# Attention pipeline: the SP queue's row loads split into a dims part and a decayed-lines part, issued earlier and with a different set of waits

A Trainium2 kernel in raw Bass, reviewed for correctness before it was run.

## The reference

~~~python
import numpy as np
import jax
import jax.numpy as jnp
def _softmax(x, axis=-1):
    return jax.nn.softmax(x, axis=axis)
def _gelu(x):
    return jax.nn.gelu(x, approximate=True)
def _silu(x):
    return jax.nn.silu(x)
def _sigmoid(x):
    return jax.nn.sigmoid(x)
def _layernorm(x, axis=-1, eps=1e-05):
    m = jnp.mean(x, axis=axis, keepdims=True)
    v = jnp.var(x, axis=axis, keepdims=True)
    return (x - m) / jnp.sqrt(v + eps)
def _scatter_add(tgt, idx, src, axis=0):
    return tgt.at[idx].add(src)
def _segment_sum(src, seg, n):
    return jax.ops.segment_sum(src, seg, n)
kernel_name = 'mk_adaln_d1_jaxref_r8_604416'
def setup_inputs(seed: int=0):
    np.random.seed(seed)
    _w = jnp.asarray
    def _L0_attn_setup():
        import jax, jax.numpy as jnp
        import numpy as np
        _J6 = jnp.array([[0, 0, 0, 0, 0, 1], [0, 0, 0, 0, -1, 0], [0, 0, 0, 1, 0, 0], [0, 0, 1, 0, 0, 0], [0, -1, 0, 0, 0, 0], [1, 0, 0, 0, 0, 0]], dtype=jnp.float32)
        _PI = jnp.array([0, 0, 0, 1, 1, 2])
        _PJ = jnp.array([1, 2, 3, 2, 3, 3])
        def exterior(p1, p2):
            L = p1[..., _PI] * p2[..., _PJ] - p1[..., _PJ] * p2[..., _PI]
            n = jnp.clip(jnp.linalg.norm(L, axis=-1, keepdims=True), 1e-12)
            return L / n
        key = jax.random.key(seed)
        ks = jax.random.split(key, 8)
        B, T, D, H = (2, 256, 128, 16)
        pd = 4
        s = 0.02
        return {'x': jax.random.normal(ks[0], (B, T, D), jnp.float32), 'w_qkv': jax.random.normal(ks[1], (3 * D, D), jnp.float32) * s, 'b_qkv': jnp.zeros((3 * D,), jnp.float32), 'w1_write': jax.random.normal(ks[2], (pd * H, D), jnp.float32) * s, 'w2_write': jax.random.normal(ks[3], (pd * H, D), jnp.float32) * s, 'w1_read': jax.random.normal(ks[4], (pd * H, D), jnp.float32) * s, 'w2_read': jax.random.normal(ks[5], (pd * H, D), jnp.float32) * s, 'w_out': jax.random.normal(ks[6], (D, D), jnp.float32) * s, 'b_out': jnp.zeros((D,), jnp.float32), 'decay_logits': jnp.full((H,), 4.6, jnp.float32), 'bias_scale': jnp.full((H,), 0.1, jnp.float32)}
    _L0_attn_in = _L0_attn_setup()
    def _L0_ffn_setup():
        import jax, jax.numpy as jnp
        import numpy as np
        E = 8
        TOP_K = 2
        D = 128
        H = 2 * D
        key = jax.random.key(seed)
        k0, k1, k2, k3, k4 = jax.random.split(key, 5)
        scale = 0.02
        x = jax.random.normal(k0, (4, 256, D), dtype=jnp.float32)
        Wg = jax.random.normal(k1, (D, E), dtype=jnp.float32) * scale
        W1 = jax.random.normal(k2, (E, D, H), dtype=jnp.float32) * scale
        W2 = jax.random.normal(k3, (E, D, H), dtype=jnp.float32) * scale
        W3 = jax.random.normal(k4, (E, H, D), dtype=jnp.float32) * scale
        return {'x': x, 'Wg': Wg, 'W1': W1, 'W2': W2, 'W3': W3}
    _L0_ffn_in = _L0_ffn_setup()
    _L0_c = _w((lambda *s: np.random.randn(*s).astype(np.float32) * 0.05)(32, 128))
    _L0_wmod = _w((lambda *s: np.random.randn(*s).astype(np.float32) * 0.05)(128, 6 * 128) * 128 ** (-0.5))
    _d = {'L0_attn_x': _L0_attn_in['x'], 'L0_attn_w_qkv': _L0_attn_in['w_qkv'], 'L0_attn_b_qkv': _L0_attn_in['b_qkv'], 'L0_attn_w1_write': _L0_attn_in['w1_write'], 'L0_attn_w2_write': _L0_attn_in['w2_write'], 'L0_attn_w1_read': _L0_attn_in['w1_read'], 'L0_attn_w2_read': _L0_attn_in['w2_read'], 'L0_attn_w_out': _L0_attn_in['w_out'], 'L0_attn_b_out': _L0_attn_in['b_out'], 'L0_attn_decay_logits': _L0_attn_in['decay_logits'], 'L0_attn_bias_scale': _L0_attn_in['bias_scale'], 'L0_ffn_Wg': _L0_ffn_in['Wg'], 'L0_ffn_W1': _L0_ffn_in['W1'], 'L0_ffn_W2': _L0_ffn_in['W2'], 'L0_ffn_W3': _L0_ffn_in['W3'], 'L0_c': _L0_c, 'L0_wmod': _L0_wmod}
    _x0 = _d['L0_attn_x']
    _d['L0_attn_x'] = jax.random.normal(jax.random.fold_in(jax.random.key(seed), 1), (32, 256, 128), dtype=_x0.dtype)
    del _x0
    return _d
def reference(L0_attn_x, L0_attn_w_qkv, L0_attn_b_qkv, L0_attn_w1_write, L0_attn_w2_write, L0_attn_w1_read, L0_attn_w2_read, L0_attn_w_out, L0_attn_b_out, L0_attn_decay_logits, L0_attn_bias_scale, L0_ffn_Wg, L0_ffn_W1, L0_ffn_W2, L0_ffn_W3, L0_c, L0_wmod):
    def _L0_attn_ref(x, w_qkv, b_qkv, w1_write, w2_write, w1_read, w2_read, w_out, b_out, decay_logits, bias_scale):
        import jax, jax.numpy as jnp
        import numpy as np
        _J6 = jnp.array([[0, 0, 0, 0, 0, 1], [0, 0, 0, 0, -1, 0], [0, 0, 0, 1, 0, 0], [0, 0, 1, 0, 0, 0], [0, -1, 0, 0, 0, 0], [1, 0, 0, 0, 0, 0]], dtype=jnp.float32)
        _PI = jnp.array([0, 0, 0, 1, 1, 2])
        _PJ = jnp.array([1, 2, 3, 2, 3, 3])
        def exterior(p1, p2):
            L = p1[..., _PI] * p2[..., _PJ] - p1[..., _PJ] * p2[..., _PI]
            n = jnp.clip(jnp.linalg.norm(L, axis=-1, keepdims=True), 1e-12)
            return L / n
        B, T, D = x.shape
        H = decay_logits.shape[0]
        dh = D // H
        pd = w1_write.shape[0] // H
        scale = dh ** (-0.5)
        qkv = (x @ w_qkv.T + b_qkv).reshape(B, T, 3, H, dh)
        qkv = jnp.transpose(qkv, (2, 0, 3, 1, 4))
        q, k, v = (qkv[0], qkv[1], qkv[2])
        std_logits = jnp.einsum('bhqd,bhkd->bhqk', q, k) * scale
        x_prev = jnp.concatenate([jnp.zeros((B, 1, D), x.dtype), x[:, :-1]], axis=1)
        w1 = (x_prev @ w1_write.T).reshape(B, T, H, pd)
        w2 = (x @ w2_write.T).reshape(B, T, H, pd)
        write_lines = exterior(w1, w2)
        r1 = (x @ w1_read.T).reshape(B, T, H, pd)
        r2 = (x @ w2_read.T).reshape(B, T, H, pd)
        read_lines = exterior(r1, r2)
        J_write = jnp.einsum('bthi,ij->bthj', write_lines, _J6)
        incidence = jnp.einsum('bqhp,bkhp->bhqk', read_lines, J_write)
        decays = jax.nn.sigmoid(decay_logits)
        pos = jnp.arange(T, dtype=x.dtype)
        diffs = pos[:, None] - pos[None, :]
        past = diffs > 0
        diffs_pos = jnp.where(past, diffs, 0.0)
        weights = decays[:, None, None] ** diffs_pos[None] * past[None].astype(x.dtype)
        bias = incidence * weights[None] * bias_scale[None, :, None, None]
        logits = std_logits + bias
        causal_mask = diffs < 0
        logits = jnp.where(causal_mask[None, None], -jnp.inf, logits)
        attn = jax.nn.softmax(logits, axis=-1)
        out = jnp.einsum('bhqk,bhkd->bqhd', attn, v).reshape(B, T, D)
        return out @ w_out.T + b_out
    def _L0_ffn_ref(x, Wg, W1, W2, W3):
        import jax, jax.numpy as jnp
        import numpy as np
        E = 8
        TOP_K = 2
        D = 128
        H = 2 * D
        logits = jnp.einsum('bsd,de->bse', x, Wg)
        top_vals, top_idx = jax.lax.top_k(logits, TOP_K)
        probs = jax.nn.softmax(top_vals, axis=-1)
        onehot = jax.nn.one_hot(top_idx, E, dtype=x.dtype)
        weights = jnp.einsum('bsk,bske->bse', probs, onehot)
        out = jnp.zeros_like(x)
        for e in range(E):
            u = jnp.einsum('bsd,dh->bsh', x, W1[e])
            v = jnp.einsum('bsd,dh->bsh', x, W2[e])
            h = u * jax.nn.sigmoid(u) * v
            y = jnp.einsum('bsh,hd->bsd', h, W3[e])
            out = out + y * weights[..., e][..., None]
        return out
    x = L0_attn_x
    mod = (_silu(L0_c) @ L0_wmod).reshape(L0_c.shape[0], 6, 1, -1)
    sa, ca, ga, sb, cb, gb = (mod[:, 0], mod[:, 1], mod[:, 2], mod[:, 3], mod[:, 4], mod[:, 5])
    ga = (2 * (ga >= 0) - 1) * jnp.maximum(jnp.abs(ga), 0.25)
    gb = (2 * (gb >= 0) - 1) * jnp.maximum(jnp.abs(gb), 0.25)
    h = _layernorm(x, axis=-1) * (1 + ca) + sa
    x = x + ga * _L0_attn_ref(h, L0_attn_w_qkv, L0_attn_b_qkv, L0_attn_w1_write, L0_attn_w2_write, L0_attn_w1_read, L0_attn_w2_read, L0_attn_w_out, L0_attn_b_out, L0_attn_decay_logits, L0_attn_bias_scale)
    h = _layernorm(x, axis=-1) * (1 + cb) + sb
    x = x + gb * _L0_ffn_ref(h, L0_ffn_Wg, L0_ffn_W1, L0_ffn_W2, L0_ffn_W3)
    return x
_drawn_inputs = setup_inputs
def setup_inputs(seed=0):
    import zlib
    import numpy as np
    out = dict(_drawn_inputs(seed))
    spreads = {'L0_attn_b_qkv': (0.0, 0.8),
     'L0_attn_b_out': (0.0, 0.341),
     'L0_attn_decay_logits': (4.599999904632568, 0.6),
     'L0_attn_bias_scale': (0.10000000149011612, 0.6)}
    factors = {'L0_attn_w_qkv': 8.0,
     'L0_attn_w1_write': 8.0,
     'L0_attn_w2_write': 8.0,
     'L0_attn_w1_read': 8.0,
     'L0_attn_w2_read': 8.0,
     'L0_attn_w_out': 7.887,
     'L0_ffn_Wg': 8.0,
     'L0_ffn_W1': 8.0,
     'L0_ffn_W2': 8.0,
     'L0_ffn_W3': 8.0}
    for name, (base, spread) in spreads.items():
        noise = np.random.default_rng([zlib.crc32(name.encode()), seed]).standard_normal(out[name].shape)
        drawn = base * np.exp(spread * noise) if base else spread * noise
        out[name] = jnp.asarray(drawn.astype(out[name].dtype))
    for name, factor in factors.items():
        out[name] = (out[name] * factor).astype(out[name].dtype)
    return out
~~~

## The kernel before

This version passed the check below.

Parts that the change does not touch are left out, as marked.

~~~python
import concourse.bass as bass
from concourse import mybir
from contextlib import ExitStack
fp32 = mybir.dt.float32
f32r = mybir.dt.float32r
bf16 = mybir.dt.bfloat16
i32 = mybir.dt.int32
u32 = mybir.dt.uint32
ALU = mybir.AluOpType
ACT = mybir.ActivationFunctionType
AX = mybir.AxisListType
P = 128
NB, T, D = 32, 256, 128
H, DH, PD = 16, 8, 4
NT = T // P
E, HF = 8, 256
NS, NR = 6, 6
COMP_K = ((0, 3, 0), (3, 2, 1), (5, 1, 2))
COMP_Q = ((0, 3, 0), (3, 2, 0), (5, 1, 0))
CAP = NB * T + P
ROW = D + 2
TILES = 136
RING = 16
XROWS = E * CAP + 8 * P
YROWS = 2 * NB * T + 16 * P
DIMS = NS * DH
LINES = NS * NR
PEAK0 = DIMS + LINES
TOP = PEAK0 + 3
MR = P // 2
INC = MR + LINES
LW = T + P
SCALE = float(DH) ** -0.5
EPS = 1e-5
MASK = -1e30
# ... lines 36 to 44 left out
JOBS = [
    (0, 1, "v", 1, 1), (0, 1, "norm", 3, 0),
    (1, 1, "lines", 3, 0), (1, 1, "head1", -1, 1),
    (2, 1, "max1", 0, 1), (2, 1, "rank", -3, 0),
    (3, 0, "attnT", -1, 1), (3, 1, "kq", 3, 0),
    (4, 1, "out", -1, 1), (4, 1, "norm2", -2, 0),
    (5, 1, "head0", 0, 1), (5, 1, "route", -2, 0),
# ... lines 52 to 54 left out
STATS = {(-4, 2): range(0, 2), **{(-3, p): range(2 + p, 3 + p) for p in range(8)},
         **{(-2, p): range(10 + 2 * p, 12 + 2 * p) for p in range(8)}, **{(-1, p): range(26 + p, 27 + p) for p in range(6)}}
GROUPS = [(0, 2), (2, 10), (10, 26), (26, NB)]
INVERSE = {(-4, 7): 0, (-3, 7): 1, (-2, 7): 2, (-1, 7): 3}
BANK = {name: bank for _, _, name, _, bank in JOBS}
def span(start, count):
    return slice(start, start + count) if isinstance(start, int) else bass.ds(start, count)
def one(batch):
    return span(batch, 1)
def live(batch):
    return not isinstance(batch, int) or 0 <= batch < NB
FILL = {(-3, 0, 1): [("norm", 0)], (-3, 1, 0): [("lines", 0)], (-3, 3, 1): [("kq", 0), ("v", 0)], (-3, 4, 1): [("norm", 1)],
        (-3, 7, 2): [("lineT", 0)],
        (-2, 0, 1): [("lines", 1)], (-2, 3, 1): [("kq", 1), ("v", 1)], (-2, 4, 1): [("norm", 2)], (-2, 7, 2): [("lineT", 1)],
        (-1, 0, 1): [("lines", 2)], (-1, 3, 1): [("kq", 2)], (-1, 4, 1): [("norm", 3)], (-1, 6, 1): [("max0", 0)],
        (-1, 7, 2): [("lineT", 2)]}
def jobs_at(b, p, place):
# ... lines 72 to 76 left out
SERIES = [(name, jb) for b in range(-4, NB + 4) for p in range(8) for place in range(3) for name, jb in jobs_at(b, p, place)]
# ... lines 78 to 85 left out
def build(nc, x, w_qkv, b_qkv, w1_write, w2_write, w1_read, w2_read, w_out, b_out,
          decay_logits, bias_scale, Wg, W1, W2, W3, c, wmod, out):
    with ExitStack() as whole:
        def sb(stack, name, shape, dt=fp32):
            return stack.enter_context(nc.sbuf_tensor(name, shape, dt))
        held = []
        def sem(name):
            held.append(nc.alloc_semaphore(name=name))
# ... lines 94 to 109 left out
        QF = [queries[:, n] for n in range(2)]
# ... lines 111 to 115 left out
        xg = nc.dram_tensor("xg", (XROWS, ROW), fp32).ap()
        yab = nc.dram_tensor("yab", (YROWS, D), fp32).ap()
        dim_rows = [nc.dram_tensor(f"dim_rows{n}", (2, DIMS, H, T), bf16).ap() for n in range(3)]
        line_rows = [nc.dram_tensor(f"line_rows{n}", (2, LINES, H, LW), bf16).ap() for n in range(3)]
        mod_rows = nc.dram_tensor("mod_rows", (NB, D), fp32).ap()
# ... lines 121 to 141 left out
        KT = [a(f"KT{n}", [P, H, T], bf16) for n in range(2)]
        KI = a("KI", [P, H, T], bf16)
        QI = a("QI", [P, H, T], bf16)
        VP = [a(f"VP{n}", [P, NT, H, 32]) for n in range(2)]
# ... lines 146 to 152 left out
def setup(nc, stack, sem, sb, v):
    x, mod, ident = v["x"], v["mod"], v["ident"]
    w_proj, decay = v["w_proj"], v["decay"]
    with stack:
# ... lines 157 to 176 left out
        tA = stack.enter_context(nc.psum_tensor("tA", [P, 512], fp32))
        tB = stack.enter_context(nc.psum_tensor("tB", [P, 512], fp32))
        tC = stack.enter_context(nc.psum_tensor("tC", [P, 512], fp32))
        tD = stack.enter_context(nc.psum_tensor("tD", [P, 512], fp32))
# ... lines 181 to 187 left out
        xd = x.rearrange("b (t p) d -> p (b t) d", p=P)
        def pairs(tile):
            return tile[:].rearrange("p h t -> p (h t)").bitcast(u32).rearrange("p (h t) -> p h t", h=H)
        with nc.Block() as block:
            @block.sync
# ... lines 193 to 207 left out
            def _(pool):
# ... lines 209 to 257 left out
                for m in range(2):
                    step(nc.gpsimd.memset(v["KT"][m][64:96].rearrange("p h t -> p (h t)").bitcast(u32), ones_pair))
                    step(nc.gpsimd.memset(pairs(v["KT"][m])[0:PEAK0, :, P // 2:P], 0))
                    step(nc.gpsimd.memset(v["VP"][m][:], 0.0))
                    step(nc.gpsimd.memset(v["VP"][m][:, :, :, DH:DH + 1], 1.0))
# ... lines 263 to 315 left out
            def _(dve):
# ... lines 317 to 321 left out
                for m in range(2):
                    nc.vector.memset(pairs(v["QF"][m])[0:PEAK0, :, 0:P // 2], 0)
                dve.wait_ge(ld_d, 16)
                step(nc.vector.tensor_scalar(lam2[:], logit[:], -1.0, None, ALU.mult))
# ... lines 326 to 375 left out
def attend(nc, whole, stack, sb, sem, signal, v):
    x_all, mod, ident = v["x_all"], v["mod"], v["ident"]
    run, onesb, trib, xg = v["run"], v["onesb"], v["trib"], v["xg"]
    dim_rows, line_rows = v["dim_rows"], v["line_rows"]
    w_proj, w_outT, bias_kq, decay = v["w_proj"], v["w_outT"], v["bias_kq"], v["decay"]
    causal, identb = v["causal"], v["identb"]
    KT2 = 2 * NT
    with stack.enter_context(ExitStack()):
        a = lambda name, shape, dt=fp32: sb(stack, name, shape, dt)
        KT, QF, KI, QI, VP = v["KT"], v["QF"], v["KI"], v["QI"], v["VP"]
# ... lines 386 to 412 left out
        PT = [a(f"PT{n}", [P, 6 * P]) for n in range(4)]
# ... lines 414 to 425 left out
        ps = lambda name, shape: stack.enter_context(nc.psum_tensor(name, shape, fp32))
# ... lines 427 to 433 left out
        pad_at = a("pad_at", [P, E], i32)
        by_tile = lambda tile: tile[0:1].rearrange("p h t -> p (h t)")[:, 0:TILES * E].rearrange("p (n e) -> p n e", e=E)
        is_past = by_tile(decay)
        past_tiles = by_tile(KI[:].rearrange("p h t -> p (h t)").bitcast(fp32).rearrange("p (h t) -> p h t", h=H))
# ... lines 438 to 448 left out
        outered, crossed, squares, sums, clamped = (signal(n) for n in ("outered", "crossed", "squares", "sums", "clamped"))
        logged, rooted, root_squared, newton_step, line_turn = signal("logged"), signal("rooted"), signal("root_squared"), signal("newton_step", 4), signal("line_turn")
        dim_high, dim_rested, dim_mid, dim_low = (signal(n) for n in ("dim_high", "dim_rested", "dim_mid", "dim_low"))
        line_decayed, line_high, line_rested, line_mid, line_low = (
            signal(n) for n in ("line_decayed", "line_high", "line_rested", "line_mid", "line_low"))
        dims_stored, lines_stored = signal("dims_stored", 16 * 6), signal("lines_stored", 16 * 6)
        rows_loaded = [signal(f"rows_loaded{n}", 64) for n in range(2)]
        lines_loaded = [signal(f"lines_loaded{n}", 32) for n in range(2)]
        pre_ready, maxed = signal("pre_ready", 8), signal("maxed", 8)
        peak_step, peaked = signal("peak_step", 4), signal("peaked", 2)
        peak_split = signal("peak_split", 4)
        peak_loaded = [signal(f"peak_loaded{n}", 16) for n in range(2)]
        inc_ready, weighed = signal("inc_ready", 8), signal("weighed", 8)
        sc_ready, exped, pv_ready = (signal(n, 8) for n in ("sc_ready", "exped", "pv_ready"))
        head_out = signal("head_out", 2)
        recip = signal("recip", 2)
        route_step = signal("route_step", 5)
        gap_exp, probs, hot_added, slots_ready, run_added = (
            signal(n) for n in ("gap_exp", "probs", "hot_added", "slots_ready", "run_added"))
        decay_cut = sem("decay_cut")
        outer_settled = sem("outer_settled")
        numbered, run_half = signal("numbered"), signal("run_half")
        scattered = signal("scattered", 64)
        counted, table_step, pads_known, padded, w_high = (
            sem(n) for n in ("counted", "table_step", "pads_known", "padded", "w_high"))
        flat = cross[:].rearrange("p k x -> p (k x)")
        triple = 3 * H
        cross_first = flat[:, 0:16 * triple].rearrange("p (k x) -> p k x", k=2)[:, :, 0:6 * triple] \
            .rearrange("p k (t x) -> p k t x", t=NT)[:, :, :, 0:triple].rearrange("p k t (r h) -> p k t r h", h=H)
        cross_last = flat[:, triple:13 * triple].rearrange("p (k x) -> p k x", k=2) \
            .rearrange("p k (t x) -> p k t x", t=NT)[:, :, :, 0:triple].rearrange("p k t (r h) -> p k t r h", h=H)
        cross_all = flat[:, 0:14 * triple].rearrange("p (k x) -> p k x", k=2)[:, :, 0:6 * triple] \
            .rearrange("p k (t x) -> p k t x", t=NT)[:, :, :, 0:2 * triple]
        def diagonal(bank_pair, n):
            return bank_pair[:, n, :].rearrange("p (t k) -> p t k", t=2)[:, :, 0:P]
        def seeded(p):
            return sc[:, 1024 * (p % 2):1024 * (p % 2) + 512].rearrange("p (n t k) -> p n t k", n=2, t=NT)
        def across(p):
            return sc[:, 512 + 256 * (p % 2):768 + 256 * (p % 2)].rearrange("p (n k) -> p n k", n=2)
        def from_first(weights, p, n):
            blocks = weights[:].rearrange("p (g k) -> p g k", g=6)
            return blocks[:, 2 * n:5 + n:4 - n, :] if p % 2 == 0 else blocks[:, n:3 + 2 * n:2 + n, :]
        def from_second(weights, p, n):
            blocks = weights[:].rearrange("p (g k) -> p g k", g=6)
            return blocks[:, 2 * n + 1, :] if p % 2 == 0 else blocks[:, 3 + 2 * n, :]
        def outer_products(eng, ops, jb):
            wait(eng, used["lines"], jb)
            wait(eng, crossed, jb - 1)
            settle(eng, outer_settled)
            for n in range(2):
                p1 = lines[:, n].rearrange("p t (i h) -> p t i h", h=H)
                p2 = lines[:, 2 + n].rearrange("p t (j h) -> p t j h", h=H)
                for t in range(NT):
                    last = ops.tensor_tensor(
                        outer[:, NT * n + t].rearrange("p (i j) h -> p i j h", i=PD),
                        p1[:, t].unsqueeze(2).broadcast_to([P, PD, PD, H]), p2[:, t].unsqueeze(1).broadcast_to([P, PD, PD, H]),
                        ALU.mult)
            last.then_inc(outered.sem, 1)
        def crosses(eng, ops, jb):
            wait(eng, outered, jb)
            wait(eng, squares, jb - 1)
            wait(eng, line_turn, jb - 1)
            by_kind = outer[:].rearrange("p (k t) f h -> p k t f h", k=2)
            ops.tensor_tensor(cross_first, by_kind[:, :, :, 1:4, :], by_kind[:, :, :, 4:13:4, :], ALU.subtract)
            for r, (f0, f1) in enumerate(((11, 14), (13, 7), (6, 9))):
                last = ops.tensor_tensor(cross_last[:, :, :, r, :], by_kind[:, :, :, f0, :], by_kind[:, :, :, f1, :], ALU.subtract)
            last.then_inc(crossed.sem, 1)
        def line_values(eng, ops, jb):
            wait(eng, root_squared, jb)
            a0, a1 = newton
            ops.tensor_tensor(a1[:], a0[:], norm_half[:], ALU.mult).then_inc(newton_step.sem, 1)
            wait(eng, newton_step, jb, 1)
            ops.tensor_tensor(a0[:], a1[:], three_halves[:].unsqueeze(2).broadcast_to([P, KT2, H]), ALU.add)\
              .then_inc(newton_step.sem, 1)
            wait(eng, newton_step, jb, 2)
            ops.tensor_tensor(a1[:], a0[:], root[:], ALU.mult).then_inc(newton_step.sem, 1)
            wait(eng, newton_step, jb, 3)
            ops.tensor_tensor(a0[:], a1[:], v["line_scale"][:], ALU.mult).then_inc(newton_step.sem, 1)
            wait(eng, newton_step, jb, 4)
            wait(eng, ready["lineT"], jb - 1)
            ops.tensor_tensor(line_tok[:].rearrange("p (k t) r h -> p k t r h", k=2),
                                    cross_all.rearrange("p k t (r h) -> p k t r h", h=H),
                                    a0[:].rearrange("p (k t) h -> p k t h", k=2).unsqueeze(3).broadcast_to([P, 2, NT, 6, H]), ALU.mult)\
              .then_inc(line_turn.sem, 1)
        def pad(eng, kind, group):
            _, rows = nc.values_load_multi_w_load_instructions(
                pad_at[0:1, group[0]:group[-1] + 1], engines=[kind], min_val=0, max_val=E * CAP - P,
                skip_runtime_bounds_check_because="the rows are worked out from counts on the chip and bounded there")
            for e, row in zip(group, rows):
                eng.dma_start(xg[span(row, P), :], pads[:, e, :]).then_inc(padded, 16)
        with nc.Block() as block:
            @block.sync
            def _(sp):
                def hold(signal, batch, k=None):
                    wait(sp, signal, batch, k)
                    settle(sp, sp_settled)
                def slots(rows):
                    return rows.rearrange("(s r) h t -> (r h) s t", s=NS)
                def spread(dst, parts, kq, done):
                    for s0, count, part in COMP_K if kq == 0 else COMP_Q:
                        src = parts[:, part:part + 1].broadcast_to([parts.shape[0], count, parts.shape[2]]) if kq == 0 else parts[:, 0:count]
                        sp.dma_start(dst[:, s0:s0 + count], src).then_inc(done, 16)
                def store_dims(jb):
                    for half in range(2):
                        hold(rows_loaded[half], jb - 3)
                    hold(dim_low, jb)
                    for kq in range(2):
                        spread(slots(dim_rows[jb % 3][kq]), dim_part[:, :, kq], kq, dims_stored.sem)
                def store_lines(jb):
                    for half in range(2):
                        hold(rows_loaded[half], jb - 3)
                        hold(lines_loaded[half], jb - 3)
                    hold(line_low, jb)
                    for kq in range(2):
                        spread(slots(line_rows[jb % 3][kq]), line_part[:, :, kq * LW:(kq + 1) * LW], kq, lines_stored.sem)
                def load_rows(jb, par, half):
                    hold(dims_stored, jb)
                    hold(lines_stored, jb)
                    hold(sc_ready, jb - 2, 4 * half + 4)
                    hold(pre_ready, jb - 1, 4 * half + 1)
                    heads, done = slice(8 * half, 8 * half + 8), rows_loaded[half].sem
                    for kq, tile in ((0, KT[par]), (1, QF[par])):
                        sp.dma_start(tile[0:DIMS, heads, :], dim_rows[jb % 3][kq, :, heads, :]).then_inc(done, 16)
                        sp.dma_start(tile[DIMS:DIMS + LINES, heads, kq * P:kq * P + P],
                                     line_rows[jb % 3][kq, :, heads, T:LW]).then_inc(done, 16)
                def load_lines(jb, half):
                    hold(lines_stored, jb)
                    hold(inc_ready, jb - 1, 4 * half + 4)
                    heads, done = slice(8 * half, 8 * half + 8), lines_loaded[half].sem
                    for kq, tile in ((0, KI), (1, QI)):
                        sp.dma_start(tile[MR:INC, heads, :], line_rows[jb % 3][kq, :, heads, 0:T]).then_inc(done, 16)
                def load_peaks(jb, par, half):
                    hold(used[f"max{half}"], jb)
                    sp.dma_start(QF[par][PEAK0:TOP, 8 * half:8 * half + 8, :], peakT[half][:]).then_inc(peak_loaded[half].sem, 16)
                def body(b, par):
                    if live(b):
                        load_peaks(b, par, 1)
                    if live(b + 1):
                        load_rows(b + 1, 1 - par, 1)
                        load_lines(b + 1, 0)
                    if live(b + 2):
                        store_lines(b + 2)
                    if live(b + 1):
                        load_peaks(b + 1, 1 - par, 0)
                        load_lines(b + 1, 1)
                    if live(b + 2):
                        load_rows(b + 2, par, 0)
                    if live(b + 3):
                        store_dims(b + 3)
                w_raw = v["w_lo"][:].bitcast(fp32).rearrange("p e (n h) -> p e n h", n=2)
                for n, w in enumerate(("W1", "W2")):
                    sp.dma_start(w_raw[:, :, n, :], v[w].rearrange("e p h -> p e h")).then_inc(v["w_loaded"], 16)
                sp.dma_start(v["w3"][:], v["W3"].rearrange("e (m p) d -> p e m d", p=P)).then_inc(v["w_loaded"], 16)
                sp.wait_ge(v["mod_stored"], 16)
                sp.wait_ge(init, 1)
                iterations(sp, body)
                sp.dma_start(xg[E * CAP:XROWS, :].rearrange("(n p) d -> p n d", p=P), pads[:, 8:16, :]).then_inc(padded, 16)
                sp.wait_ge(pads_known, 1)
                pad(sp, mybir.EngineType.SP, range(0, 4))
                sp.wait_ge(padded, 16 * (E + 1))
            @block.tensor
            def _(pe):
                def incidences(b, p):
                    if p % 4 == 0:
                        wait(pe, lines_loaded[p // 4], b)
                    wait(pe, exped, b, p - 1)
                    for n in range(2):
                        h = 2 * p + n
                        for t in range(NT):
                            blk = slice(t * P, (t + 1) * P)
                            last = nc.tensor.matmul(seeded(p)[:, n, t, :], KI[0:INC, h, blk], QI[0:INC, h, blk],
                                                    start=n == 0 and t == 0, stop=True, skip_group_check=True)
                    last.then_inc(inc_ready.sem, 1)
                def scores(b, par, p):
                    wait(pe, weighed, b, p + 1)
                    wait(pe, exped, b, p)
                    if p % 4 == 0:
                        wait(pe, peak_loaded[p // 4], b)
                    for n in range(2):
                        h = 2 * p + n
                        first, second = slice(0, P), slice(P, T)
                        nc.tensor.matmul(seeded(p)[:, n, 0, :], KT[par][0:TOP, h, first], QF[par][0:TOP, h, first], start=False, stop=True,
                                         skip_group_check=True)
                        nc.tensor.matmul(across(p)[:, n, :], KT[par][0:TOP, h, first], QF[par][0:TOP, h, second], start=True, stop=True)
                        last = nc.tensor.matmul(seeded(p)[:, n, 1, :], KT[par][0:TOP, h, second], QF[par][0:TOP, h, second],
                                                start=False, stop=True, skip_group_check=True)
                    last.then_inc(sc_ready.sem, 1)
                def prescores(b, par, p):
                    if p % 4 == 0:
                        wait(pe, rows_loaded[p // 4], b)
                    wait(pe, maxed, b, p)
                    for n in range(2):
                        h = 2 * p + n
                        nc.tensor.matmul(pre[:, n, 0:P], QF[par][0:DIMS + LINES, h, 0:P], KT[par][0:DIMS + LINES, h, 0:P], start=True, stop=False)
                        nc.tensor.matmul(pre[:, n, P:3 * P], QF[par][0:DIMS + LINES, h, P:T], KT[par][0:DIMS + LINES, h, :], start=False, stop=False)
                        last = nc.tensor.matmul(diagonal(pre, n), identb[:], causal[:].unsqueeze(1).broadcast_to([P, 2, P]),
                                                start=False, stop=True)
                    last.then_inc(pre_ready.sem, 1)
                def values_out(b, par, p):
                    if p == 0:
                        wait(pe, used["v"], b)
                    if p % 4 == 0:
                        wait(pe, head_out, b, p // 4)
                    wait(pe, exped, b, p + 3)
                    quad = p % 2
                    heads = [(32 * k, 2 * (p + 2 * (k // 2)) + k % 2, k % 2, PT[(p + 2 * (k // 2)) % 4]) for k in range(4)]
                    for row, h, n, weights in heads:
                        nc.tensor.matmul(pv[row:row + 32, quad, :].rearrange("p (g q) -> p g q", g=2), VP[par][:, 0, h, :],
                                         from_first(weights, p, n), start=True, stop=False)
                    for row, h, n, weights in heads:
                        last = nc.tensor.matmul(pv[row:row + 32, quad, P:T] if quad == 0 else pv[row:row + 32, quad, 0:P],
                                                VP[par][:, 1, h, :], from_second(weights, p, n), start=False, stop=True)
                    last.then_inc(pv_ready.sem, 2)
                def job(name, jb):
                    par = jb % 2
                    if (was := before(name, jb)) is not None:
                        wait(pe, used[was[0]], was[1])
                    B = bank[BANK[name]]
                    if name == "norm":
                        wait(pe, normed, jb)
                        for t in range(NT):
                            last = nc.tensor.transpose(B[:, t * P:(t + 1) * P], xhat[:, t, :], ident[:])
                    elif name == "kq":
                        wait(pe, used["norm"], jb)
                        for n in range(2):
                            last = nc.tensor.matmul(B[:, n * T:(n + 1) * T], w_proj[:, n * D:(n + 1) * D], hT[par][:, 1:T + 1],
                                                    start=True, stop=True)
                    elif name == "lines":
                        wait(pe, used["norm"], jb)
                        for t in range(NT):
                            o = t * 256
                            nc.tensor.matmul(B[:, o + 64:o + 256], hT[par][:, 1 + t * P:1 + (t + 1) * P], w_proj[:, 448:640],
                                             start=True, stop=True)
                            last = nc.tensor.matmul(B[:, o:o + 64], hT[par][:, t * P:(t + 1) * P], w_proj[:, 384:448],
                                                    start=True, stop=True)
                    elif name == "lineT":
                        wait(pe, line_turn, jb)
                        for k in range(KT2):
                            last = nc.tensor.transpose(B[0:6 * H, k * P:(k + 1) * P], line_tok[:, k].rearrange("p c h -> p (c h)"),
                                                       ident[:])
                    elif name == "v":
                        wait(pe, used["norm"], jb)
                        for t in range(NT):
                            last = nc.tensor.matmul(B[:, t * P:(t + 1) * P], hT[par][:, 1 + t * P:1 + (t + 1) * P],
                                                    w_proj[:, 2 * D:3 * D], start=True, stop=True)
                    elif name[:-1] == "max":
                        half = int(name[-1])
                        wait(pe, peak_split, jb, 2 * half + 2)
                        for t in range(NT):
                            last = nc.tensor.matmul(B[0:24, t * P:(t + 1) * P], peak_part[half][:, t].rearrange("p c h -> p (c h)"),
                                                    identb[:], start=True, stop=True)
                    elif name[:-1] == "head":
                        wait(pe, head_out, jb, int(name[-1]) + 1)
                        for t in range(NT):
                            for quad in range(2):
                                half = t if quad == 0 else 1 - t
                                last = nc.tensor.transpose(B[:, (2 * t + quad) * P:(2 * t + quad + 1) * P],
                                                           headT[:, quad * T + half * P:quad * T + (half + 1) * P], ident[:])
                    elif name == "attnT":
                        wait(pe, used["head1"], jb)
                        for t in range(NT):
                            last = nc.tensor.transpose(B[:, t * P:(t + 1) * P], attn[:, t, :], ident[:])
# ... lines 711 to 713 left out
                    elif name == "res":
                        wait(pe, used["out"], jb)
                        settle(pe, pe_settled)
                        for t in range(NT):
                            blk = slice(t * P, (t + 1) * P)
                            nc.tensor.matmul(B[:, blk], ident[:], x_all[:, span(jb * T + t * P, P)], start=True, stop=False)
                            last = nc.tensor.matmul(B[:, blk], yT[:, blk], ident[:], start=False, stop=True)
# ... lines 721 to 775 left out
            def _(dve):
                def body(b, par):
                    for p in range(8):
# ... lines 779 to 791 left out
                        if live(pb):
                            half, i = pp // 4, 2 * (pp % 4)
                            wait(dve, pre_ready, pb, pp + 1)
                            if pp % 4 == 0:
                                wait(dve, peak_step, pb - 1, 2 * half + 2)
# ... lines 797 to 808 left out
                def bank_copies(b, p):
                    if p == 3 and live(b - 3):
# ... lines 811 to 813 left out
                        B = bank[BANK["rank"]]
# ... lines 815 to 834 left out
                def extras(b, par, p):
# ... lines 836 to 849 left out
                    if p == 5 and live(b - 2):
# ... lines 851 to 853 left out
                        B = bank[BANK["route"]]
# ... lines 855 to 910 left out
                def heads_norm(jb, half):
                    wait(dve, ready[f"head{half}"], jb)
                    wait(dve, used[f"head{1 - half}"], jb if half else jb - 1)
                    B = bank[BANK[f"head{half}"]][:, :].rearrange("p (t q r) -> p t q r", t=NT, r=32)
# ... lines 915 to 955 left out
            def _(act):
                def evacuate(name, jb, par):
                    B = bank[BANK[name]]
                    wait(act, ready[name], jb)
                    done = used[name].sem
                    if name == "norm":
                        wait(act, ready["v"], jb - 2)
                        nc.scalar.activation(hT[par][:, 1:T + 1], B[:, 0:T], ACT.Identity, bias=mod[:, 0, one(jb)],
                                             scale=mod[:, 1, one(jb)]).then_inc(done, 1)
                    elif name == "kq":
                        wait(act, dim_rested, jb - 1)
                        for n in range(2):
                            last = nc.scalar.activation(dim_val[:, n, :], B[:, n * T:(n + 1) * T], ACT.Identity,
                                                        bias=bias_kq[:, n:n + 1])
                        last.then_inc(done, 1)
                    elif name == "lineT":
                        wait(act, line_low, jb - 1)
                        nc.scalar.activation(line_val[:].rearrange("p (n k) -> p n k", n=2)[:, :, 0:T],
                                             B[0:6 * H, :].rearrange("p (n k) -> p n k", n=2), ACT.Copy).then_inc(done, 1)
                    elif name == "lines":
                        wait(act, outered, jb - 1)
                        nc.scalar.activation(lines[:], B[:, :].rearrange("p (t s i) -> p s t i", t=NT, s=4), ACT.Copy).then_inc(done, 1)
                    elif name == "v":
                        wait(act, pv_ready, jb - 2)
                        nc.scalar.activation(VP[par][:, :, :, 0:DH], B[:, 0:T].rearrange("p (t h d) -> p t h d", t=NT, d=DH),
                                             ACT.Copy).then_inc(done, 1)
                    elif name[:-1] == "max":
                        half = int(name[-1])
                        wait(act, peak_loaded[half], jb - 1)
                        nc.scalar.activation(peakT[half][:], B[0:24, 0:T], ACT.Copy, scale=-1.0).then_inc(done, 1)
                    elif name == "res":
                        nc.scalar.activation(x_all[:, span(jb * T, T)], B[:, 0:T], ACT.Copy).then_inc(done, 1)
                    elif name == "attnT":
                        nc.scalar.activation(attnT[:], B[:, 0:T], ACT.Copy).then_inc(done, 1)
                    elif name == "out":
                        wait(act, ready["res"], jb - 1)
                        nc.scalar.activation(yT[:], B[:, 0:T], ACT.Identity, bias=v["gate_bias"][:, one(jb)],
                                             scale=mod[:, 2, one(jb)]).then_inc(done, 1)
                    elif name == "norm2":
                        wait(act, ready["back"], jb - 1)
                        nc.scalar.activation(h2T[:], B[:, 0:T], ACT.Identity, bias=mod[:, 3, one(jb)],
                                             scale=mod[:, 4, one(jb)]).then_inc(done, 1)
                    elif name == "back":
                        wait(act, scattered, jb - 2)
                        nc.scalar.activation(stage[par][:, :, :, 0:D], B[:, 0:T].rearrange("p (t d) -> p t d", t=NT).unsqueeze(2)
                                             .broadcast_to([P, NT, 2, D]), ACT.Copy).then_inc(done, 1)
                def squared(jb):
                    wait(act, crossed, jb)
# ... lines 1004 to 1006 left out
                def exponentials(b, p):
                    wait(act, sc_ready, b, p + 1)
                    wait(act, pv_ready, b, (-2, 0, 0, 0, 2, 4, 4, 4)[p])
                    window = slice(6 * P * (p % 2), 6 * P * (p % 2) + 6 * P)
                    nc.scalar.activation(PT[p % 4][:], sc[:, window], ACT.Exp).then_inc(exped.sem, 1)
                def heads_out(jb, half):
# ... lines 1013 to 1016 left out
                def body(b, par):
                    for p in range(8):
# ... lines 1019 to 1047 left out
                        if p == 3 and live(b + 3):
                            wait(act, used["kq"], b + 3)
                            wait(act, dims_stored, b + 2)
                            nc.scalar.activation(dim_part[:, 0], dim_val[:], ACT.Copy).then_inc(dim_high.sem, 1)
# ... lines 1052 to 1076 left out
                def weights_first(e):
                    if e == 0:
                        act.wait_ge(v["w_loaded"], 16 * 3)
                        wait(act, sc_ready, NB - 1)
                        wait(act, pre_ready, NB - 1)
                    nc.scalar.activation(w_hi[:, e, :], w_lo[:, e, :].bitcast(fp32), ACT.Copy).then_inc(w_high, 1)
                def normalise(jb, rs, nb, xhat, read, done):
                    wait(act, read, jb - 1)
                    settle(act, act_settled)
                    for t in range(NT):
                        last = nc.scalar.activation(xhat[:, t, :], x_all[:, span(jb * T + t * D, D)], ACT.Identity,
                                                    bias=nb[:, t:t + 1], scale=rs[:, t:t + 1])
                    last.then_inc(done.sem, 1)
                act.wait_ge(init, 1)
                nc.scalar.preload_act_table_set("natural_log_exp_and_others")
# ... lines 1092 to 1095 left out
            def _(pool):
# ... lines 1097 to 1141 left out
                def first_inverse(group):
# ... lines 1143 to 1150 left out
                    nc.gpsimd.tensor_tensor(nb1[:, lo:hi], nm1[:, lo:hi], rs1[:, lo:hi], ALU.mult).then_inc(shift.sem, 1)
                def inverse_std(jb, var, mv, ve, nm, stepped, rs, done, nb, shift, last_read):
                    wait(pool, var, jb)
                    settle(pool, pool_settled)
# ... lines 1155 to 1157 left out
                    wait(pool, last_read, jb - 1)
                    nc.gpsimd.tensor_tensor(rs[:], ve[:], v["neg_half"][:], ALU.pow).then_inc(done.sem, 1)
                    wait(pool, done, jb)
                    nc.gpsimd.tensor_tensor(nb[:], nm[:], rs[:], ALU.mult).then_inc(shift.sem, 1)
                def split_peaks(jb, half):
# ... lines 1163 to 1205 left out
def experts(nc, whole, sb, sem, signal, v):
# ... lines 1207 to 1209 left out
    QN = NB * NT // 4
    with whole.enter_context(ExitStack()) as stack:
# ... lines 1212 to 1222 left out
        ps = lambda name, shape: stack.enter_context(nc.psum_tensor(name, shape, fp32))
# ... lines 1224 to 1239 left out
        LAST = TILES // RING
# ... lines 1241 to 1251 left out
        def quarter(c):
            return c // 4, slice(4 * (c % 4), 4 * (c % 4) + 4)
        def eighth(o):
            return slice(o % 2 * QN // 2, (o % 2 + 1) * QN // 2)
        def tile_at(i, r):
            return i * RING + r
# ... lines 1258 to 1429 left out
_INS = ["x", "w_qkv", "b_qkv", "w1_write", "w2_write", "w1_read", "w2_read", "w_out", "b_out", "decay_logits", "bias_scale"]
_INS = ["L0_attn_" + n for n in _INS] + ["L0_ffn_Wg", "L0_ffn_W1", "L0_ffn_W2", "L0_ffn_W3", "L0_c", "L0_wmod"]
def kernel(**inputs):
# ... lines 1433 to 1438 left out
    for name in _INS:
        arr = _np.ascontiguousarray(inputs[name])
        arrays[f"in_{name}"] = arr
        args.append(nc.dram_tensor(f"in_{name}", arr.shape, _mybir.dt.from_np(arr.dtype), kind="ExternalInput").ap())
    out = nc.dram_tensor("out", (NB, T, D), _mybir.dt.float32, kind="ExternalOutput").ap()
# ... lines 1444 to 1446 left out
~~~

## The change

The change brings the key and query rows of the next batches into `KT` and `QF` sooner, so that `prescores` on TensorE waits less for DMA. `load_rows` becomes `load_dims`, which needs only `dims_stored`, and `load_decayed`, which needs `lines_stored`. The half-1 loads move to the top of the SP body, and the half-0 dims load moves ahead of `load_peaks`. The wait on `pre_ready` is dropped, with `sc_ready` of two batches earlier as the remaining guard.

~~~diff
--- before.py
+++ after.py
@@ -560,18 +560,21 @@
                         hold(lines_loaded[half], jb - 3)
                     hold(line_low, jb)
                     for kq in range(2):
                         spread(slots(line_rows[jb % 3][kq]), line_part[:, :, kq * LW:(kq + 1) * LW], kq, lines_stored.sem)
-                def load_rows(jb, par, half):
+                def load_dims(jb, par, half):
                     hold(dims_stored, jb)
+                    hold(sc_ready, jb - 2, 4 * half + 4)
+                    heads = slice(8 * half, 8 * half + 8)
+                    for kq, tile in ((0, KT[par]), (1, QF[par])):
+                        sp.dma_start(tile[0:DIMS, heads, :], dim_rows[jb % 3][kq, :, heads, :]).then_inc(rows_loaded[half].sem, 16)
+                def load_decayed(jb, par, half):
                     hold(lines_stored, jb)
                     hold(sc_ready, jb - 2, 4 * half + 4)
-                    hold(pre_ready, jb - 1, 4 * half + 1)
-                    heads, done = slice(8 * half, 8 * half + 8), rows_loaded[half].sem
+                    heads = slice(8 * half, 8 * half + 8)
                     for kq, tile in ((0, KT[par]), (1, QF[par])):
-                        sp.dma_start(tile[0:DIMS, heads, :], dim_rows[jb % 3][kq, :, heads, :]).then_inc(done, 16)
-                        sp.dma_start(tile[DIMS:DIMS + LINES, heads, kq * P:kq * P + P],
-                                     line_rows[jb % 3][kq, :, heads, T:LW]).then_inc(done, 16)
+                        sp.dma_start(tile[DIMS:PEAK0, heads, kq * P:kq * P + P], line_rows[jb % 3][kq, :, heads, T:LW])\
+                          .then_inc(rows_loaded[half].sem, 16)
                 def load_lines(jb, half):
                     hold(lines_stored, jb)
                     hold(inc_ready, jb - 1, 4 * half + 4)
                     heads, done = slice(8 * half, 8 * half + 8), lines_loaded[half].sem
@@ -580,20 +583,24 @@
                 def load_peaks(jb, par, half):
                     hold(used[f"max{half}"], jb)
                     sp.dma_start(QF[par][PEAK0:TOP, 8 * half:8 * half + 8, :], peakT[half][:]).then_inc(peak_loaded[half].sem, 16)
                 def body(b, par):
+                    if live(b + 1):
+                        load_dims(b + 1, 1 - par, 1)
+                        load_decayed(b + 1, 1 - par, 1)
                     if live(b):
                         load_peaks(b, par, 1)
                     if live(b + 1):
-                        load_rows(b + 1, 1 - par, 1)
                         load_lines(b + 1, 0)
                     if live(b + 2):
                         store_lines(b + 2)
+                        load_dims(b + 2, par, 0)
                     if live(b + 1):
                         load_peaks(b + 1, 1 - par, 0)
+                    if live(b + 2):
+                        load_decayed(b + 2, par, 0)
+                    if live(b + 1):
                         load_lines(b + 1, 1)
-                    if live(b + 2):
-                        load_rows(b + 2, par, 0)
                     if live(b + 3):
                         store_dims(b + 3)
                 w_raw = v["w_lo"][:].bitcast(fp32).rearrange("p e (n h) -> p e n h", n=2)
                 for n, w in enumerate(("W1", "W2")):
~~~

## The check

The check is the build for the chip, then a run in the instruction-level simulator with its race detector on. The run must end, and the outputs must be finite and agree with the reference within bounds. The ways it can end:

A. it passes
B. a data race: two accesses to the same memory (SBUF, PSUM or DRAM) that nothing orders, a PSUM bank conflict among them
C. a semaphore race: a wait that different increments can meet, or an increment or clear that is not ordered with a wait and can change what the wait sees
D. deadlock or hang: instructions wait on each other for ever, whether the build finds the cycle, the simulator stops, or the run times out
E. NaN or inf turns up in an output or on the way
F. wrong values: finite, but they differ from the reference by more than the check allows
G. a read of memory that was never written or still holds another tile's data, or an access out of bounds
H. the build refuses the kernel: no space, an operand or instruction that the hardware rules do not allow, or a check of the builder such as low-precision accumulation
I. the chip stops the program with an error

## The review, before the run

**Tile reuse in `KT`/`QF`.** The loads for jb overwrite the tiles of jb-2. Their readers are `prescores(jb-2)` and `scores(jb-2)`. Both new functions keep `hold(sc_ready, jb - 2, 4 * half + 4)`, which covers all four head pairs of the half. `prescores` of the same heads precede `scores` through the peak chain. Safe. The two loads write disjoint partitions, 0:48 and 48:84, and `PEAK0` equals `DIMS + LINES`.

**DRAM rows.** `load_dims` holds `dims_stored` and `load_decayed` holds `lines_stored`. Row buffers rotate by three. `store_dims` and `store_lines` still hold `rows_loaded[half], jb - 3`, and the lines path also holds `lines_loaded`. Safe.

**`dims_stored` with a later store in flight.** The half-1 load of b+1 at the top of body(b) follows `store_dims(b+2)`, issued in body(b-1). The half-0 load of b+1 in body(b-1) already held `dims_stored(b+1)` before that store. That wait is therefore met by one set of increments only. `lines_stored` works out the same way.

**Counts.** Each batch and half gets 2 + 2 DMAs of 16, so 64, which matches `signal(f"rows_loaded{n}", 64)`.

**`rows_loaded` shared by successive batches.** PE waits for 64·(b+1) at `prescores(b, 4*half)`. Increments for b+1 must not start before that wait is passed, unless SP has itself waited for all of batch b's loads. `hold(pre_ready, jb - 1, 4 * half + 1)` stated this directly and is now gone. In the old order `load_peaks` ahead of each load implied it too; now the half-1 load and the half-0 dims load run ahead of `load_peaks`.

In steady state `sc_ready(jb-2, 4*half+4)` replaces it if PE issues `prescores(jb-1, 4*half)` before `scores(jb-2, 4*half+3)`. `max0` of batch b+1 sits at p=6 of iteration b, and `max1` of batch b at p=2. So `prescores(b+1, 0)` must come at about p=2 or earlier, ahead of `scores(b, 3)` at about p=3. The half-1 case is the same, shifted by four. This holds for jb ≥ 2, as far as the omitted PE body can be inferred.

**Start-up, jb = 1: the place that deserves the least trust.** `sc_ready` of batch -1 asks for at most zero, so it orders nothing.
- Half 0: `load_dims(1, ·, 0)` runs in body(-1) before `load_peaks(0, ·, 0)`. The latest SP holds are `line_low(1)` and `dims_stored(1)`. Batch 0's four DMAs (64) and batch 1's two (32) share `rows_loaded[0]`, while PE waits for 64. The wait is ordered only if the `line_low(1)` chain passes DVE after its `pre_ready(0, 1)` wait, or ACT after a PE job that follows `prescores(0, 0)`, such as `kq` 2 at p=3. SP places `store_lines` near p=3, so such a path is plausible, but no visible line proves it.
- Half 1: `load_dims(1, ·, 1)` follows `load_peaks(0, ·, 0)`, which holds `max0` of batch 0 at p=6. That orders it if `prescores(0, 4)` is issued before that job.

By time alone, batch 0's loads should land well before `line_low(1)`, so wrong data is unlikely. Only an ordering check would object.

**Deadlock.** The top of body(b) needs `scores(b-1, 7)` and `lines_stored(b+1)`. Both come from work whose SP inputs were issued in body(b-1) or earlier. `load_dims(b+2, 0)` needs `scores(b, 3)`, which uses peaks and lines loaded earlier. `load_decayed(b+2, 0)` needs the store issued just above it. No cycle found.

**Initialisation and numerics.** The zero and one fills of `KT`/`QF` precede `init`, which SP waits on. The values moved are unchanged.

Chances: A 0.50, B 0.04, C 0.38, D 0.04, E 0.005, F 0.02, G 0.005, H 0.01, I 0.00.

Forecast: A

## The result

The version failed with a semaphore race.

~~~text
SemaphoreRace: SP (I-385) increments semaphore 173:rows_loaded0 from 64 to 80 and is not ordered after PE (I-2617)'s wait for it >= 64, which can be met by SP (I-343) (incremented it to 48), SP (I-344) (incremented it to 64) and also by SP (I-344) (incremented it to 64) and this update: on hardware the wait may pass after either.
~~~

## The repair

A later version passed the same check. Against the failing version:

~~~diff
--- before.py
+++ after.py
@@ -558,18 +558,19 @@
                     for half in range(2):
                         hold(rows_loaded[half], jb - 3)
                         hold(lines_loaded[half], jb - 3)
                     hold(line_low, jb)
                     for kq in range(2):
                         spread(slots(line_rows[jb % 3][kq]), line_part[:, :, kq * LW:(kq + 1) * LW], kq, lines_stored.sem)
                 def load_dims(jb, par, half):
                     hold(dims_stored, jb)
                     hold(sc_ready, jb - 2, 4 * half + 4)
+                    hold(pre_ready, jb - 1, 4 * half + 1)
                     heads = slice(8 * half, 8 * half + 8)
                     for kq, tile in ((0, KT[par]), (1, QF[par])):
                         sp.dma_start(tile[0:DIMS, heads, :], dim_rows[jb % 3][kq, :, heads, :]).then_inc(rows_loaded[half].sem, 16)
                 def load_decayed(jb, par, half):
                     hold(lines_stored, jb)
                     hold(sc_ready, jb - 2, 4 * half + 4)
                     heads = slice(8 * half, 8 * half + 8)
                     for kq, tile in ((0, KT[par]), (1, QF[par])):
                         sp.dma_start(tile[DIMS:PEAK0, heads, kq * P:kq * P + P], line_rows[jb % 3][kq, :, heads, T:LW])\
~~~

## Why

**The fault.** `rows_loaded[0]` counts the landed row loads of half 0 for every batch, 64 per batch (`signal(f"rows_loaded{n}", 64)`). PE waits on it in `prescores`, with `wait(pe, rows_loaded[p // 4], b)`; for batch 0 at p = 0 that is >= 64. The count means "batch 0 has landed" only if no load of batch 1 can increment it while a load of batch 0 is still in flight; ordering batch 1's loads after PE's wait gives that.

**The increments, in SP order.**
- In `body(-2)`, `load_dims(0, par, 0)` issues two DMAs, to 16 and 32. `load_decayed(0, par, 0)` issues two more, to 48 and 64. These last two fit I-343 and I-344.
- In `body(-1)`, `load_dims(1, par, 0)` issues the fifth increment, from 64 to 80. This fits I-385. Both matches assume that the counter starts at zero and is not rebased, which the values in the message suggest.

**What holds the fifth increment back.** `hold(dims_stored, jb)` and the `line_low` hold of the preceding `store_lines` concern batch 1's own data. `hold(sc_ready, jb - 2, 4 * half + 4)` asks for 8·(-1) + 4 = -4, so it orders nothing. The detector found no order from PE's wait to this DMA.

By the message, the wait can be met in two ways. In one, the four loads of batch 0 give 64. In the other, two dims loads, I-344 and I-385 give 16 + 16 + 16 + 16 = 64 while I-343 is still in flight. Under the code order above, I-343 is the load of the decayed lines into `KT`.

**How the change opened it.** The old `load_rows` had `hold(pre_ready, jb - 1, 4 * half + 1)`. As a tile guard that line looks spare: batch jb - 1 uses the tile of the other parity, and `sc_ready` of jb - 2 protects the tile being overwritten. Its work was to protect the counter.

The old order gave a second guard. `load_peaks` of batch 0, half 0, which holds `used["max0"]`, stood ahead of the load of batch 1. The change removed the hold and also moved the half-0 dims load ahead of that `load_peaks`.

**The repair.** It restores `hold(pre_ready, jb - 1, 4 * half + 1)` in `load_dims`. For jb = 1 and half 0 this is `pre_ready` >= 1. The increment comes from the last matmul of `prescores(0, par, 0)`, and PE issues that matmul after the wait in question. SP therefore cannot issue the fifth increment until the wait has passed. This cures the race and does not merely silence the check.

`load_decayed` needs no hold of its own, because for each batch and half it follows `load_dims` on the same SP queue. The split into two functions, `PEAK0` in place of `DIMS + LINES`, and the moved half-1 loads all remain in the repaired version.

**Not settled.** The message names only half 0 and the first pair of batches. Whether half 1 at jb = 1, where `sc_ready` is also void, would have raced too is not shown. Nor is it shown whether `sc_ready` alone suffices from jb = 2 on. Keeping the half-0 dims load behind `load_peaks` without the restored hold is not run.

## On a chip

The Trainium skill's page "DMA: Bandwidth & Descriptors" says that DMAs in flight on one semaphore can fill each other's count, and reports stale reads on trn2 from that cause. Here that would mean `prescores` of batch 0 reading rows of `KT` that have not landed. By the code, I-343 would have to be still in flight after SP's later stores, loads and holds, which looks unlikely, but nothing shown measures it, and no run on a chip is shown.

## The review in hindsight

The review named the cause and chose another letter. It identified `load_dims(1, ·, 0)` in `body(-1)`, the void `sc_ready` wait, the lost `pre_ready` hold and the 64 + 32 on one semaphore, and gave C 0.38.

The step that went wrong is the weight given to the path in "SP places `store_lines` near p=3, so such a path is plausible, but no visible line proves it". The review's own next remark, "Only an ordering check would object", was right, and the check was an ordering check, with the race detector on. Landing time does not bear on it, so an order that no visible line proves should have weighed towards a race.

The visible tables also spoke against the hoped-for path. `(-2, 7, 2): [("lineT", 1)]` and `(-2, 3, 1): [("kq", 1), ("v", 1)]` place batch 1's line and dims jobs on PE in trip -2. `max0` of batch 0 stands at `(-1, 6, 1)`. The chains to `line_low(1)` and `dims_stored(1)` thus start from jobs that need not follow `prescores(0, 0)`. A path through the program order of ACT or DVE lay in lines left out and could not be excluded, but both visible guards that gave the order, the hold on `pre_ready` and the place behind `load_peaks`, were taken away by the change.

## What to carry to other kernels

When a wait before a DMA is dropped, ask what it guarded besides the destination tile. A completion semaphore shared by successive batches also needs the next batch's DMA to be ordered after the consumer's wait for the previous batch, or after all of the previous batch's increments. Work out such waits with numbers for the first trips, since a guard that looks two batches back asks for zero or less there and orders nothing. Under a race detector, an order that rests on timing counts as no order.
